# A change to a kernel

A Trainium2 kernel in raw Bass. Each change is traced through the code before it is run; then its result is given, and at the end why.

## The inputs

From the reference program:

~~~python
kernel_name = 'mk_cond_resid_d4_seqx_r4_1e3813'
~~~

The reference program's inputs, by name, type and shape:

~~~text
x: float32 [16, 256, 256]
cond_1024: float32 [16, 256]
L0_cond_Wx: float32 [256, 256]
L0_cond_Wh: float32 [256, 256]
L0_cond_b: float32 [256]
L1_cond_Wx: float32 [256, 1024]
L1_cond_Wh: float32 [256, 1024]
L1_cond_b: float32 [1024]
L2_cond_gate_w: float32 [768, 4]
L2_cond_gate_b: float32 [4]
L2_cond_time_w: float32 [256, 8]
L2_cond_time_b: float32 [8]
L2_cond_ew1: float32 [4, 256, 1024]
L2_cond_eb1: float32 [4, 1024]
L2_cond_ew2: float32 [4, 1024, 256]
L2_cond_eb2: float32 [4, 256]
L2_cond_sw1: float32 [256, 1024]
L2_cond_sb1: float32 [1024]
L2_cond_sw2: float32 [1024, 256]
L2_cond_sb2: float32 [256]
L3_cond_base_up: float32 [256, 256]
L3_cond_base_down: float32 [256, 256]
L3_cond_ln_gamma: float32 [256]
L3_cond_ln_beta: float32 [256]
L3_cond_W1: float32 [256, 256]
L3_cond_bias1: float32 [256]
L3_cond_W2: float32 [256, 8192]
L3_cond_bias2: float32 [8192]
~~~

## The kernel

This version passes the check below. Parts that the changes do not touch are left out, as marked.

~~~python
from contextlib import ExitStack
import concourse.bass as bass
from concourse import mybir
F32 = mybir.dt.float32
F16 = mybir.dt.float16
I32 = mybir.dt.int32
ALU = mybir.AluOpType
ACT = mybir.ActivationFunctionType
AX_X = mybir.AxisListType.X
P = 128
B, T, D = 16, 256, 256
C = D // P
U = 16
NB = T // U
G = 8
E = 4
SHARED = E
F = 1024
M = F // P
R = 8
K3 = 3 * R
Q = 4
HI, LO = 0, 1
S_RNN = 64.0
S_LSTM = 64.0
S_W1 = 256.0
S_W2 = 256.0
S_AD = 64.0
S_LOW = 8.0
HEAD, WRIST = T // 3, 2 * (T // 3)
SEGMENTS = [(0, HEAD), (HEAD, WRIST), (WRIST, T)]
FO_TILES = [2, 3, 4, 5]
IG_TILES = [0, 1, 6, 7]
def build_program(nc, a, out, scratch):
    ctx = ExitStack()
    with ctx:
        def sb(name, shape, dt):
            return ctx.enter_context(nc.sbuf_tensor(name, shape, dt))
        def sem(name):
# ... lines 40 to 54 stand in the diff
        id64 = sb("id64", [P, P], F16)
        XR = seq[:, 10240:11264].rearrange("p (h c t b) -> p h c t b", h=2, c=C, t=U)
# ... lines 57 to 104 left out
        st = sb("st", [B, 4], F32)
        lnwb = GH[0:B].rearrange("b i h n -> b (i h n)").bitcast(F32)
        gamma, beta = lnwb[:, 0:D], lnwb[:, D:2 * D]
        lnT = sb("lnT", [P, C, B], F32)
# ... lines 109 to 141 stand in the diff
            pe_fo pe_ig a_fo a_ig v_fc v_ig v_c2 v_cell a_tc v_hh v_h2 v_hl v_x2
            pe_h a_g v_gh v_gl pe_d pe_y v_y
            pe_mod v_seg v_oh v_wm v_idx v_ln a_ln v_route v_own p_b1 p_bias pe_w2 v_low pe_row a_row v_row
            pe_ad v_ad v_x3 pe_e0 pe_e1 v_e0 v_e1 a_e0 a_e1 v_w0 v_w1 a_x3 p_x3
# ... lines 146 to 179 stand in the diff
            for b in range(3):
# ... lines 181 to 186 left out
        @block.sync
# ... lines 188 to 227 stand in the diff
                sp.dma_start(out[bass.ds(b, 1), :, :].rearrange("o (k p) d -> p (o k) d", p=P),
                             y4[:, slot]).then_inc(s[f"st_out{slot}"], 16)
            def step(b, slot, prev, this, next1, next2):
                if next2:
                    sp.wait_ge(s["pe_e1"], b + 1)
# ... lines 233 to 241 left out
        def _(pool):
# ... lines 243 to 310 left out
            def x3_lo(b, slot):
                pool.wait_ge(s["a_x3"], b + 1)
                x = X[:, :, bass.ds(b, 1), :].rearrange("p c o t -> p c (o t)")
                TT(X3[:, slot, LO], x, X3[:, slot, HI], ALU.subtract).then_inc(s["p_x3"], 1)
            x3_lo(0, 0)
            adapter_steps(pool, step)
# ... lines 317 to 337 stand in the diff
                for dst, src in small:
# ... lines 339 to 369 stand in the diff
                act.wait_ge(s["pe_r"], n + 1)
# ... lines 371 to 373 left out
                nc.scalar.activation(RH[:, r % 2, HI], z, ACT.Tanh, scale=1 / S_RNN).then_inc(s["a_rh"], 1)
# ... lines 375 to 383 left out
            def lstm_cell(blk, u):
                n = blk * U + u
                act.wait_ge(s["v_c2"], n + 1)
                nc.scalar.activation(tc[:], c2[:], ACT.Tanh, scale=0.5).then_inc(s["a_tc"], 1)
            def gelu(tile, m, scale, bias, banks):
                act.wait_ge(s["pe_h"], tile + 1)
# ... lines 390 to 398 stand in the diff
                        rnn_step(it + 1, u)
                    lstm_cell(it, u)
                    if not first:
# ... lines 402 to 409 stand in the diff
                gelu(NB * M + m, m, 1 / S_W1, sb1[:, m:m + 1], HB)
                if m == 1:
# ... lines 412 to 421 stand in the diff
                    j = n % (2 * M)
# ... lines 423 to 463 left out
        def _(dve):
# ... lines 465 to 479 left out
            dve.wait_ge(s["ld_cond"], 16)
# ... lines 481 to 484 left out
            link(V.reduce_sum(st[:, 2:3], sq[:, :], AX_X))
# ... lines 486 to 492 stand in the diff
            V.tensor_copy(condT[:].rearrange("p c b -> p (c b)"), bank[4][:, 0:C * B]).then_inc(s["v_cond"], 1)
            dve.wait_ge(s["pe_cond"], 2)
            V.tensor_copy(lnT[:].rearrange("p c b -> p (c b)"), bank[4][:, C * B:2 * C * B]).then_inc(s["v_cond"], 1)
            dve.wait_ge(s["v_cond"], 2)
            flat = condT[:].rearrange("p c b -> p (c b)")
# ... lines 498 to 502 left out
            V.tensor_tensor(lasth(LH, LO), cond2[:], lasth(LH, HI), ALU.subtract).then_inc(s["v_cond"], 1)
            dve.wait_ge(s["ld_bias"], 64)
            dve.wait_ge(s["v_const"], 3)
            for lo, hi_, scale in ((0, 3 * D, S_LSTM), (3 * D, 4 * D, 2 * S_LSTM), (4 * D, 5 * D, S_RNN)):
                link(V.tensor_scalar(bias_hi[:, lo:hi_], bias_rows[:, lo:hi_], scale, None, ALU.mult))
                link(V.tensor_copy(bias_pad[0:1, lo:hi_], bias_hi[0:1, lo:hi_]))
# ... lines 509 to 527 stand in the diff
                c, part_ = piece % C, piece // C
                src = X[:, c, :, bass.ds(blk * U, U)]
                dst = [XR[:, h, c].rearrange("p t b -> p b t") for h in (HI, LO)]
                if part_ == 0:
                    V.tensor_copy(dst[HI], src).then_inc(s["v_xr"], 1)
                else:
                    dve.wait_ge(s["v_xr"], blk * 4 + 2)
                    V.tensor_tensor(dst[LO], src, dst[HI], ALU.subtract).then_inc(s["v_xr"], 1)
# ... lines 536 to 558 left out
            def lstm_step(blk, u):
# ... lines 560 to 578 left out
                V.scalar_tensor_tensor(hh, to, 1.0, tc[:], ALU.add, ALU.mult).then_inc(s["v_hh"], 1)
                if not isinstance(n, int) or n > 0:
                    dve.wait_ge(s["v_x2"], n)
                V.scalar_tensor_tensor(h2[:], to, 1.0, tc[:], ALU.add, ALU.mult).then_inc(s["v_h2"], 1)
                dve.wait_ge(s["v_h2"], n + 1)
                dve.wait_ge(s["v_hh"], n + 1)
# ... lines 585 to 597 stand in the diff
            def cut_sums(h):
                if h == HI:
                    dve.wait_ge(s["v_x2p"], 2 * (NB - 1))
# ... lines 601 to 614 left out
            def means2():
# ... lines 616 to 619 left out
                V.tensor_scalar(silu[:], silu[:], 0.25, None, ALU.mult).then_inc(s["v_seg"], 1)
            def modulation():
                dve.wait_ge(s["pe_mod"], 1)
                bias = time_b[:, :].rearrange("p (j o) -> p j o", o=1).to_broadcast([P, 2 * E, B])
                link(V.tensor_tensor(mod[:], zg[:, E:3 * E], bias, ALU.add))
                link(V.tensor_scalar(mod[:, 0:E], mod[:, 0:E], 1.0, None, ALU.add))
# ... lines 626 to 632 stand in the diff
                        extras[u]()
                    if not first:
                        if u == 0:
                            for k in range(3):
                                split_x2(it - 1, k)
# ... lines 638 to 643 stand in the diff
                        split_x(it + 2, (u - 3) // 2)
# ... lines 645 to 651 stand in the diff
            dve.wait_ge(s["v_x2"], T)
            for k in (2, 0, 1):
                split_x2(NB - 1, k)
            dve.wait_ge(s["v_sum"], NB)
# ... lines 656 to 717 left out
            for k in range(2):
# ... lines 719 to 735 stand in the diff
            V.tensor_scalar(down, down, S_AD, None, ALU.mult).then_inc(s["v_ad"], 1)
            def routed_split(i, n):
                split_g((NB + 1) * M + i * (4 * M) + n, n)
            def routed_out(b, k, seg):
                lo, hi_ = SEGMENTS[seg]
# ... lines 741 to 797 left out
        def _(pe):
# ... lines 799 to 809 left out
            last.then_inc(s["pe_cond"], 1)
            pe.wait_ge(s["v_ln"], 2)
            pe.wait_ge(s["v_cond"], 1)
            for c in range(C):
                last = nc.tensor.transpose(bank[4][:, (C + c) * B:(C + c + 1) * B], ln[:, c * P:(c + 1) * P],
# ... lines 815 to 836 stand in the diff
                    z = RB[:, m * 256:(m + 1) * 256]
# ... lines 838 to 890 left out
            def hidden(tile, w, x, bank_, free):
                free()
                for c in range(C):
                    last = three(bank_[:, 0:256], lambda h: w(h, c), lambda h: x(h, c), c == 0, c == C - 1)
                last.then_inc(s["pe_h"], 1)
            def down_(tile, j, w, first, last_, ybank):
                pe.wait_ge(s["v_gl"], tile + 1)
                for c in range(C):
                    last = three(ybank[:, c * 256:(c + 1) * 256], lambda h: w(h, c),
                                 lambda h: GH[:, j % 4, h], first and c == 0, last_)
                last.then_inc(s["pe_d"], 1)
            def shared_hidden(blk, m):
                tile = blk * M + (M + m)
                def free():
# ... lines 905 to 930 stand in the diff
                for e in range(2 * E):
                    for c in range(C):
                        last = MM(bank[4][:, (E + e) * B:(E + e + 1) * B], time_w[:, c, e:e + 1].to_broadcast([P, P]),
                                  silu[:, c * B:(c + 1) * B], start=(e == 0 and c == 0), stop=(c == C - 1),
                                  skip_group_check=True)
                last.then_inc(s["pe_mod"], 1)
            def logits():
                pe.wait_ge(s["v_gate"], 1)
                for e in range(E):
                    for f in range(6):
                        rhs = gate_in[:, f // 2, (f % 2) * B:(f % 2 + 1) * B]
# ... lines 942 to 957 stand in the diff
                    if not last:
                        rnn_step(it + 1, u)
                    elif u == 12:
                        modulation()
                    if u < 8:
                        if u == 0:
                            pe.wait_ge(s["p_x1l"], it * U + U)
                        lstm_x(1, u)
                    elif not last:
                        if u == 8:
                            pe.wait_ge(s["p_x1l"], it * U + (U + G))
                        lstm_x(0, u - 8)
                    if not first:
                        for kind, m in FILL[u]:
                            if kind == "h":
# ... lines 973 to 982 stand in the diff
            block_steps(NB - 1, False, True, False)
            for j in range(M + 2):
                if j < M:
                    shared_hidden(NB - 1, j)
                if j == 0:
# ... lines 988 to 1000 stand in the diff
                for kk in range(C):
                    last = nc.tensor.transpose(bank[5][:, l * 256 + kk * P:l * 256 + (kk + 1) * P],
# ... lines 1003 to 1018 stand in the diff
                k, m = j // M, j % M
# ... lines 1020 to 1026 stand in the diff
                experts = [[expert_of(b, k) for k in range(2)] for b in batches]
# ... lines 1028 to 1091 left out
_order += [("d", M - 2), ("d", M - 1)]
# ... lines 1093 to 1099 stand in the diff
def kernel(**inputs):
# ... lines 1101 to 1105 left out
    for name, value in inputs.items():
        v = _np.ascontiguousarray(value)
# ... lines 1108 to 1114 stand in the diff
~~~

## The check

Each version is built for the chip and then run in the instruction-level simulator with its race detector on. The run must end, and the outputs must be finite and agree with the reference within bounds. A version can fail by a data race, a semaphore race, a deadlock, NaN or inf, wrong values, a read of memory that it has not written, or a refusal by the build. The simulator fills memory that was never written with NaN and refuses most reads of bytes that still belong to an earlier tile.

## Change 1, to the kernel above

~~~diff
--- before.py
+++ after.py
@@ -40,15 +40,19 @@
             return ctx.enter_context(nc.semaphore(name))
         X = sb("X", [P, C, B, T], F32)
         XHL = sb("XHL", [P, 2, C, B, T], F16)
-        WE1 = sb("WE1", [P, E + 1, 2, C, F], F16)
-        WE2 = sb("WE2", [P, E + 1, 2, M, D], F16)
+        WE = sb("WE", [P, 2 * (E + 1), 2, C * F], F16)
+        SW1 = WE[:, 2 * SHARED].rearrange("p h (c f) -> p h c f", c=C)
+        SW2 = WE[:, 2 * SHARED + 1].rearrange("p h (m d) -> p h m d", m=M)
         seq = sb("seq", [P, 12288], F16)
         LW = seq[:, 0:8192].rearrange("p (h w c n) -> p h w c n", h=2, w=2, c=C)
         RW = seq[:, 8192:10240].rearrange("p (h w c n) -> p h w c n", h=2, w=2, c=C)
         stage = [sb(f"stage{i}", [P, 2048], F32) for i in range(2)]
-        brow = WE2[0:64, E - 1].rearrange("p h m d -> p (h m d)")
+        brow = WE[0:64, 2 * SHARED].rearrange("p h n -> p (h n)")
         bias_rows = brow[:, 0:2 * 5 * D].bitcast(F32)
         bias_hi = brow[:, 10 * D:15 * D]
+        before_sw2 = WE[:, 2 * SHARED + 1].rearrange("p h n -> p (h n)").bitcast(F32)
+        rnn_raw = before_sw2[:, 0:2 * C * D].rearrange("p (w c n) -> p w c n", w=2, c=C)
+        AW1 = before_sw2[:, 2 * C * D:3 * C * D].rearrange("p (c n) -> p c n", c=C)
         bias_pad = sb("bias_pad", [P, 5 * D], F16)
         ones_pad = sb("ones_pad", [P, 256], F16)
         idf = sb("idf", [P, P], F32)
@@ -109,33 +113,35 @@
         bias1 = sb("bias1", [P, C], F32)
         hidT = sb("hidT", [P, C, B], F32)
         bias2 = sb("bias2", [P, Q * C, R], F32)
-        AW1 = WE1[:, E - 1, HI].rearrange("p c f -> p (c f)")[:, 0:2 * C * D].bitcast(F32).rearrange(
-            "p (c n) -> p c n", c=C)
         bank = [ctx.enter_context(nc.psum_tensor(f"bank{i}", [P, 512], F32)) for i in range(8)]
         FO, IG = bank[0:2], bank[2:4]
         RB, HB, YB = bank[4], bank[5:7], bank[7]
         mid_bank = [bank[0:2], bank[6:8]]
-        xin = XHL[:].rearrange("p h c b t -> p (h c b t)").bitcast(F32).rearrange("p (n d) -> p n d", d=D)
-        dead = seq[:, 0:8192].bitcast(F32)
-        w2_stage = [seq[:, 4096 * i:4096 * (i + 1)].bitcast(F32).rearrange("p (k n) -> p k n", k=C) for i in range(3)]
+        xhl_flat = XHL[:].rearrange("p h c b t -> p (h c b t)")
+        xin = xhl_flat.bitcast(F32).rearrange("p (s b d) -> p s b d", s=2, b=B)
+        w2_in = [WE[:, g].rearrange("p h n -> p (h n)").bitcast(F32).rearrange("p (c n) -> p c n", c=C)
+                 for g in range(Q * C)]
+        lowT = xhl_flat[:, 2048:4096].bitcast(F32).rearrange("p (g b r) -> p g b r", g=Q * C, b=B)
+        rows = [[XHL[:, h, k, 0:4, P:2 * P] for k in range(2)] for h in (HI, LO)]
+        dead = stage[0]
         down, up, upT = [dead[:, i * C * D:(i + 1) * C * D].rearrange("p (c n) -> p c n", c=C) for i in range(3)]
-        lowT = stage[0][:, 0:Q * D].rearrange("p (g b r) -> p g b r", g=Q * C, b=B)
-        rows = stage[1][:, 0:Q * D].bitcast(F16).rearrange("p (h q d) -> p h q d", h=2, q=Q)
         spare = stage[1][:, Q * D:]
         before = spare[:, 0:256].rearrange("p (j e b) -> p j e b", j=E, e=E)
         wprod = spare[:, 256:640].rearrange("p (k e s b) -> p k e s b", k=2, e=E, s=3)
         tmp_bm = spare[:, 640:896].rearrange("p (k b m) -> p k b m", k=2, b=B)
         tmp_y = spare[:, 896:992].rearrange("p (c n) -> p c n", c=C)
-        low = [stage[0][0:K3, Q * D + 512 * i:Q * D + 512 * (i + 1)].bitcast(F16) for i in range(2)]
-        adead = WE1[:].rearrange("p e h c f -> p (e h c f)")
+        low = [stage[1][0:K3, 512 * i:512 * (i + 1)].bitcast(F16) for i in range(2)]
+        adead = WE[:].rearrange("p j h n -> p (j h n)")
         weff = adead[:, 0:4096].rearrange("p (s q h c n) -> p s q h c n", s=2, q=2, h=2, c=C)
         X3 = adead[:, 4096:6144].rearrange("p (s h c t) -> p s h c t", s=2, h=2, c=C)
         MH = adead[:, 6144:8192].rearrange("p (s h c t) -> p s h c t", s=2, h=2, c=C)
-        fdead = WE2[:].rearrange("p e h m d -> p (e h m d)").bitcast(F32)
+        fdead = adead[:, 8192:16384].bitcast(F32)
         weff_f = fdead[:, 0:2048].rearrange("p (s q c n) -> p s q c n", s=2, q=2, c=C)
         mid = fdead[:, 2048:3072].rearrange("p (s c t) -> p s c t", s=2, c=C)
         y4 = fdead[:, 3072:4096].rearrange("p (s k d) -> p s k d", s=2, k=2)
-        names = """ld_stage0 ld_stage1 ld_x ld_small ld_cond ld_bias ld_w2_0 ld_w2_1 ld_w2_2 ld_updown ld_low0 ld_low1 st_scratch st_out0 st_out1
+        names = """ld_stage0 ld_stage1 ld_small ld_first ld_cond ld_bias ld_rnn
+            ld_x0 ld_x1 ld_x2 ld_x3 ld_x4 ld_x5 ld_x6 ld_x7
+            ld_w2_0 ld_w2_1 ld_w2_2 ld_w2_3 ld_w2_4 ld_w2_5 ld_w2_6 ld_w2_7 ld_updown ld_low0 ld_low1 st_scratch st_out0 st_out1
             a_whi v_wlo g_const v_const pe_x a_x v_x
             pe_cond v_cond a_cond v_gate pe_gate a_gate v_xr v_x2p v_sum
             pe_rx pe_r a_rh  p_rlo p_x1 p_x1h p_x1l
@@ -146,34 +152,30 @@
             pe_id pe_mid a_mid v_mid pe_out a_out""".split()
         s = {n: sem(n) for n in names}
         block = ctx.enter_context(nc.Block())
-        def weight_jobs():
-            wide = lambda x: x.rearrange("(c p) n -> p c n", p=P)
-            jobs = []
-            jobs.append(([(lambda st: st[:, 0:512].rearrange("p (c n) -> p c n", c=C), wide(a["L0_cond_Wx"])),
-                          (lambda st: st[:, 512:1024].rearrange("p (c n) -> p c n", c=C), wide(a["L0_cond_Wh"]))],
-                         [(lambda st: st[:, 0:1024], S_RNN,
-                           *[RW[:, h].rearrange("p w c n -> p (w c n)") for h in (HI, LO)])]))
-            for w, name, scale in ((0, "L1_cond_Wx", S_LSTM), (1, "L1_cond_Wh", S_LSTM / 2)):
-                four = lambda st: st[:, :].rearrange("p (c n) -> p c n", c=C)
-                jobs.append(([(four, wide(a[name]))],
-                             [(lambda st: st[:, :].rearrange("p (c n) -> p c n", c=C)[:, :, 0:3 * D], scale,
-                               *[LW[:, h, w, :, 0:3 * D] for h in (HI, LO)]),
-                              (lambda st: st[:, :].rearrange("p (c n) -> p c n", c=C)[:, :, 3 * D:], 2 * scale,
-                               *[LW[:, h, w, :, 3 * D:] for h in (HI, LO)])]))
-            for e in [SHARED, *range(E)]:
-                w1 = a["L2_cond_sw1"] if e == SHARED else a["L2_cond_ew1"][e]
-                w2 = a["L2_cond_sw2"] if e == SHARED else a["L2_cond_ew2"][e]
-                jobs.append(([(lambda st: st[:, :].rearrange("p (c n) -> p c n", c=C), wide(w1))],
-                             [(lambda st: st[:, :], S_W1,
-                               *[WE1[:, e, h].rearrange("p c n -> p (c n)") for h in (HI, LO)])]))
-                jobs.append(([(lambda st: st[:, :].rearrange("p (m n) -> p m n", m=M), wide(w2))],
-                             [(lambda st: st[:, :], S_W2,
-                               *[WE2[:, e, h].rearrange("p m n -> p (m n)") for h in (HI, LO)])]))
-            return jobs
-        JOBS = weight_jobs()
-        pieces_after = [sum(len(j[1]) for j in JOBS[:n + 1]) for n in range(len(JOBS))]
-        def loads_after(n):
-            return 16 * sum(len(JOBS[i][0]) for i in range(n % 2, n + 1, 2))
+        PIECE = 256
+        N_RNN, N_LSTM, N_MATRIX = 1, 16, 8
+        LSTM_SPLIT = N_RNN + N_LSTM
+        SHARED_SPLIT = LSTM_SPLIT + 2 * N_MATRIX
+        ALL_SPLIT = SHARED_SPLIT + 2 * E * N_MATRIX
+        def rnn_piece():
+            flat = lambda t: t.rearrange("p w c n -> p (w c n)")
+            return flat(rnn_raw), S_RNN, flat(RW[:, HI]), flat(RW[:, LO])
+        def lstm_piece(i):
+            w, c, gate = i // 8, i // 4 % 2, i % 4
+            scale = (S_LSTM, S_LSTM / 2)[w] * (2 if gate == 3 else 1)
+            at = slice(gate * D, (gate + 1) * D)
+            return (stage[w][:, (i % 8) * PIECE:(i % 8 + 1) * PIECE], scale, LW[:, HI, w, c, at], LW[:, LO, w, c, at])
+        def shared_piece(i):
+            w, at = i // N_MATRIX, slice(i % N_MATRIX * PIECE, (i % N_MATRIX + 1) * PIECE)
+            j = 2 * SHARED + w
+            return stage[w][:, at], (S_W1, S_W2)[w], WE[:, j, HI, at], WE[:, j, LO, at]
+        def expert_piece(j, i):
+            at = slice(i * PIECE, (i + 1) * PIECE)
+            part_ = lambda h: WE[:, bass.ds(j, 1), h, at].rearrange("p o n -> p (o n)")
+            return stage[0][:, at], S_W1, part_(HI), part_(LO)
+        EXPERT_WINDOWS = (3, 5, 7, 9, 11, 13, 14, 15)
+        def x_tiles(half, i):
+            return X[:, i % C, 4 * (i // C):4 * (i // C) + 4, half * P:(half + 1) * P]
         def in_slot(b, slot):
             return b * 8 + (16 - 8 * slot)
         def adapter_steps(engine, step):
@@ -188,40 +190,54 @@
         def _(sp):
             with nc.allow_non_contiguous_dma(reason="small tables, once"):
                 sp.dma_start(cond[:, :], a["cond_1024"]).then_inc(s["ld_cond"], 16)
-                for n, (loads, _) in enumerate(JOBS):
-                    if n >= 2:
-                        sp.wait_ge(s["v_wlo"], pieces_after[n - 2])
-                    for view, src in loads:
-                        sp.dma_start(view(stage[n % 2]), src).then_inc(s[f"ld_stage{n % 2}"], 16)
-                    if n == 0:
-                        sp.wait_ge(s["g_const"], 3)
-                        for row in (0, 32):
-                            sp.dma_start(bias_rows[row:row + 1, 0:4 * D],
-                                         a["L1_cond_b"].rearrange("(a n) -> a n", a=1)).then_inc(s["ld_bias"], 16)
-                            sp.dma_start(bias_rows[row:row + 1, 4 * D:5 * D],
-                                         a["L0_cond_b"].rearrange("(a n) -> a n", a=1)).then_inc(s["ld_bias"], 16)
-                w2 = a["L3_cond_W2"].rearrange("(k p) n -> p k n", p=P)
+                wide = lambda w: w.rearrange("(c p) n -> p c n", p=P)
+                def load_x(half, quarter):
+                    some = slice(4 * quarter, 4 * quarter + 4)
+                    sp.dma_start(xin[:, half, some, :], a["x"][some, half * P:(half + 1) * P, :].rearrange("b t d -> t b d")
+                                 ).then_inc(s[f"ld_x{half * 4 + quarter}"], 16)
+                for quarter in range(4):
+                    load_x(0, quarter)
+                for w, name in enumerate(("L0_cond_Wx", "L0_cond_Wh")):
+                    sp.dma_start(rnn_raw[:, w], wide(a[name])).then_inc(s["ld_rnn"], 16)
+                sp.wait_ge(s["g_const"], 3)
+                for row in (0, 32):
+                    sp.dma_start(bias_rows[row:row + 1, 0:4 * D],
+                                 a["L1_cond_b"].rearrange("(a n) -> a n", a=1)).then_inc(s["ld_bias"], 16)
+                    sp.dma_start(bias_rows[row:row + 1, 4 * D:5 * D],
+                                 a["L0_cond_b"].rearrange("(a n) -> a n", a=1)).then_inc(s["ld_bias"], 16)
+                for w, name in enumerate(("L1_cond_Wx", "L1_cond_Wh")):
+                    sp.dma_start(stage[w][:, :].rearrange("p (c n) -> p c n", c=C), wide(a[name])
+                                 ).then_inc(s[f"ld_stage{w}"], 16)
+                for quarter in range(4):
+                    load_x(1, quarter)
                 for g in range(Q * C):
-                    if g == 0:
-                        sp.wait_ge(s["pe_ig"], T)
-                        sp.wait_ge(s["v_hl"], T)
-                    if g >= 3:
-                        sp.wait_ge(s["pe_w2"], g - 2)
-                    sp.dma_start(w2_stage[g % 3], w2[:, :, g * 1024:(g + 1) * 1024]).then_inc(s[f"ld_w2_{g % 3}"], 16)
-                sp.wait_ge(s["pe_w2"], Q * C)
+                    sp.dma_start(w2_in[g], wide(a["L3_cond_W2"])[:, :, g * 1024:(g + 1) * 1024]
+                                 ).then_inc(s[f"ld_w2_{g}"], 16)
+                sp.wait_ge(s["v_wlo"], N_RNN + N_LSTM // 2)
+                sp.dma_start(stage[0][:, :].rearrange("p (c n) -> p c n", c=C), wide(a["L2_cond_sw1"])
+                             ).then_inc(s["ld_stage0"], 16)
+                sp.wait_ge(s["v_wlo"], LSTM_SPLIT)
+                sp.dma_start(stage[1][:, :].rearrange("p (m n) -> p m n", m=M), wide(a["L2_cond_sw2"])
+                             ).then_inc(s["ld_stage1"], 16)
+                for j in range(2 * E):
+                    sp.wait_ge(s["v_wlo"], SHARED_SPLIT + j * N_MATRIX if j else LSTM_SPLIT + N_MATRIX)
+                    src = a[("L2_cond_ew1", "L2_cond_ew2")[j % 2]][j // 2]
+                    sp.dma_start(stage[0][:, :].rearrange("p (c n) -> p c n", c=(C, M)[j % 2]), wide(src)
+                                 ).then_inc(s["ld_stage0"], 16)
+                    if j == 0:
+                        sp.wait_ge(s["a_row"], 2)
+                        sp.wait_ge(s["v_row"], 2)
+                        for q in range(Q):
+                            for place, h in enumerate((HI, LO, HI) if q in LEFT else (HI, HI, LO)):
+                                row = rows[h][q // 2][:, q % 2 * 2:q % 2 * 2 + 2, :]
+                                dst = scratch[place, :, q, :].rearrange("n (i d) -> n i d", i=2)
+                                sp.dma_start(dst, row).then_inc(s["st_scratch"], 16)
+                sp.wait_ge(s["v_wlo"], ALL_SPLIT)
                 for dst, name in ((down, "L3_cond_base_down"), (up, "L3_cond_base_up")):
-                    sp.dma_start(dst, a[name].rearrange("(c p) n -> p c n", p=P)).then_inc(s["ld_updown"], 16)
-                sp.wait_ge(s["a_row"], 2)
-                sp.wait_ge(s["v_row"], 2)
-                n_scratch = 0
-                for q in range(Q):
-                    for place, h in enumerate((HI, LO, HI) if q in LEFT else (HI, HI, LO)):
-                        for_b = scratch[:, place * R:(place + 1) * R, q, :]
-                        sp.dma_start(for_b, rows[:, h, q, :]).then_inc(s["st_scratch"], 16)
-                        n_scratch += 1
-                sp.wait_ge(s["st_scratch"], 16 * n_scratch)
+                    sp.dma_start(dst, wide(a[name])).then_inc(s["ld_updown"], 16)
+                sp.wait_ge(s["st_scratch"], N_SCRATCH)
             def load_low(b, slot):
-                sp.dma_start(low[slot], scratch[bass.ds(b, 1), :, :, :].rearrange("o r q d -> (o r) (q d)")
+                sp.dma_start(low[slot], scratch[:, bass.ds(b * R, R), :, :].rearrange("h r q d -> h r (q d)")
                              ).then_inc(s[f"ld_low{slot}"], 16)
             def store_out(b, slot):
                 sp.wait_ge(s["a_out"], b * 2 + 2)
@@ -317,21 +333,20 @@
         @block.scalar
         def _(act):
             act.sem_inc(s["a_g"], M)
-            for b in range(B):
-                act.dma_start(xin[8 * b:8 * b + 8, :, :], a["x"][b].rearrange("(n t) d -> t n d", t=8)
-                              ).then_inc(s["ld_x"], 16)
             with nc.allow_non_contiguous_dma(reason="small tables, once"):
                 cols = lambda name, k: a[name].rearrange("(m p) -> p m", p=P)
+                for dst, src in ((gamma[:, :], a["L3_cond_ln_gamma"].partition_broadcast(B)),
+                                 (beta[:, :], a["L3_cond_ln_beta"].partition_broadcast(B)),
+                                 (bias1[:, :], cols("L3_cond_bias1", C)),
+                                 (AW1[:, :, :], a["L3_cond_W1"].rearrange("(c p) n -> p c n", p=P))):
+                    act.dma_start(dst, src).then_inc(s["ld_first"], 16)
                 small = [(sb1[:, :], cols("L2_cond_sb1", M)), (sb2[:, :], cols("L2_cond_sb2", C)),
-                         (bias1[:, :], cols("L3_cond_bias1", C)),
                          (gate_w[:, :, :], a["L2_cond_gate_w"].rearrange("(f p) e -> p f e", p=P)),
                          (time_w[:, :, :], a["L2_cond_time_w"].rearrange("(c p) e -> p c e", p=P)),
                          (gate_b[:, :], a["L2_cond_gate_b"].partition_broadcast(P)),
                          (time_b[:, :], a["L2_cond_time_b"].partition_broadcast(P)),
                          (bias2[:, :, :], a["L3_cond_bias2"].rearrange("(g p r) -> p g r", p=P, r=R)),
-                         (gamma[:, :], a["L3_cond_ln_gamma"].partition_broadcast(B)),
-                         (beta[:, :], a["L3_cond_ln_beta"].partition_broadcast(B)),
-                         (AW1[:, :, :], a["L3_cond_W1"].rearrange("(c p) n -> p c n", p=P))]
+                         ]
                 small += [(eb1[:, e, :], a["L2_cond_eb1"][e].rearrange("(m p) -> p m", p=P)) for e in range(E)]
                 small += [(eb2[:, e, :], a["L2_cond_eb2"][e].rearrange("(m p) -> p m", p=P)) for e in range(E)]
                 assert len(small) == N_SMALL
@@ -339,31 +354,27 @@
                     act.dma_start(dst, src).then_inc(s["ld_small"], 16)
             act.wait_ge(s["v_ln"], 1)
             nc.scalar.activation(st[:, 1:2], st[:, 3:4], ACT.Sqrt).then_inc(s["a_ln"], 1)
-            done = 0
-            for n, (_, pieces) in enumerate(JOBS):
-                act.wait_ge(s[f"ld_stage{n % 2}"], loads_after(n))
-                for view, scale, hi, _lo in pieces:
-                    if n == len(JOBS) - 2:
-                        act.wait_ge(s["pe_cond"], 3)
-                    if n == len(JOBS) - 1:
-                        act.wait_ge(s["v_const"], 4)
-                    nc.scalar.activation(hi, view(stage[n % 2]), ACT.Copy, scale=scale).then_inc(s["a_whi"], 1)
-                if n == 2:
-                    for j in range(NB):
-                        act.wait_ge(s["pe_x"], j + 1)
-                        src = bank[2 + j % 2][:, 0:256].rearrange("p (n b t) -> p b n t", n=2, b=B)
-                        nc.scalar.activation(X[:, 1, :, j * 16:(j + 1) * 16].rearrange("p b (n t) -> p b n t", n=2),
-                                             src, ACT.Copy).then_inc(s["a_x"], 1)
             for m in range(C):
                 if m == 0:
                     act.wait_ge(s["pe_cond"], 3)
-                    act.wait_ge(s["ld_small"], 16 * N_SMALL)
+                    act.wait_ge(s["ld_first"], 16 * N_FIRST)
                 nc.scalar.activation(hidT[:, m, :], bank[4][:, 64 + m * B:64 + (m + 1) * B], ACT.Gelu,
                                      bias=bias1[:, m:m + 1]).then_inc(s["a_cond"], 1)
             act.wait_ge(s["v_cond"], 1)
             nc.scalar.preload_act_table_set(GELU_TANH_SET)
             nc.scalar.activation(tcond[:, :], condT[:, :, :].rearrange("p c b -> p (c b)"), ACT.Tanh, scale=0.5
                                  ).then_inc(s["a_cond"], 1)
+            def weight_hi(piece):
+                view, scale, hi, _lo = piece
+                nc.scalar.activation(hi, view, ACT.Copy, scale=scale).then_inc(s["a_whi"], 1)
+            def x_first_half(i):
+                act.wait_ge(s["pe_x"], i + 1)
+                nc.scalar.activation(x_tiles(0, i), bank[i % 4][:, :].rearrange("p (b t) -> p b t", b=4), ACT.Copy
+                                     ).then_inc(s["a_x"], 1)
+            for i in range(0, 8, 2):
+                x_first_half(i)
+            act.wait_ge(s["ld_rnn"], 32)
+            weight_hi(rnn_piece())
             def rnn_step(blk, r):
                 n = blk * U + r
                 z = RB[:, :].rearrange("p (m t b) -> p m t b", m=C, t=U)[:, :, r, :]
@@ -390,9 +401,15 @@
                 act.wait_ge(s["v_gl"], tile - 1)
                 nc.scalar.activation(gel[:, m % 2, :], banks[m % len(banks)][:, 0:256], ACT.Gelu_apprx_tanh,
                                      scale=scale, bias=bias).then_inc(s["a_g"], 1)
+            piece = 0
             for r in range(U):
                 rnn_step(0, r)
-            def block_steps(it, first, last):
+                for _ in range(LSTM_PIECES[r]):
+                    if piece % 8 == 0:
+                        act.wait_ge(s[f"ld_stage{piece // 8}"], 16)
+                    weight_hi(lstm_piece(piece))
+                    piece += 1
+            def block_steps(it, first, last, matrix=False):
                 for u in range(U):
                     lstm_gates(it, u)
                     if not last:
@@ -402,8 +419,29 @@
                         for kind, m in FILL[u]:
                             if kind == "h":
                                 gelu(it * M + m, m, 1 / S_W1, sb1[:, m:m + 1], HB)
+                    if first:
+                        if u % N_MATRIX == 0:
+                            act.wait_ge(s[f"ld_stage{u // N_MATRIX}"], 32)
+                        if u == 0:
+                            act.wait_ge(s["v_const"], 4)
+                        weight_hi(shared_piece(u))
+                        if u in ROW_WINDOWS:
+                            row_hi(ROW_WINDOWS.index(u))
+                    if matrix and u in EXPERT_WINDOWS:
+                        i = EXPERT_WINDOWS.index(u)
+                        if i == 0:
+                            act.wait_ge(s["ld_stage0"], it * 16 + 32)
+                        weight_hi(expert_piece(it - 1, i))
+            def row_hi(k):
+                act.wait_ge(s["pe_row"], k + 1)
+                if k == 0:
+                    act.wait_ge(s["pe_x"], 16)
+                nc.scalar.activation(rows[HI][k], bank[(7, 5)[k]][:, :].rearrange("p (i d) -> p i d", i=4),
+                                     ACT.Copy, scale=S_LOW).then_inc(s["a_row"], 1)
             block_steps(0, True, False)
-            with act.Fori(1, NB - 1) as it:
+            with act.Fori(1, 2 * E + 1) as it:
+                block_steps(it, False, False, matrix=True)
+            with act.Fori(2 * E + 1, NB - 1) as it:
                 block_steps(it, False, False)
             block_steps(NB - 1, False, True)
             for m in range(M):
@@ -412,10 +450,6 @@
                     act.wait_ge(s["v_gate"], 2)
                     nc.scalar.activation(pr[:], lg[:], ACT.Exp).then_inc(s["a_gate"], 1)
                     nc.scalar.preload_act_table_set(GELU_TANH_SET)
-            for k in range(2):
-                act.wait_ge(s["pe_row"], k + 1)
-                nc.scalar.activation(rows[:, HI, 2 * k:2 * k + 2, :].rearrange("p q d -> p (q d)"), bank[2 + k][:, :],
-                                     ACT.Copy, scale=S_LOW).then_inc(s["a_row"], 1)
             act.wait_ge(s["p_b1"], 2 * E - 1)
             with act.Fori(0, B // 2) as i:
                 for n in range(4 * M):
@@ -486,7 +520,7 @@
             V.tensor_scalar(st[:, 3:4], st[:, 2:3], 1.0 / D, 1e-5, ALU.mult, ALU.add).then_inc(s["v_ln"], 1)
             dve.wait_ge(s["a_ln"], 1)
             link(V.reciprocal(st[:, 0:1], st[:, 1:2]))
-            dve.wait_ge(s["ld_small"], 16 * N_SMALL)
+            dve.wait_ge(s["ld_first"], 16 * N_FIRST)
             link(V.scalar_tensor_tensor(ln[:, :], ln[:, :], st[:, 0:1], gamma[:, :], ALU.mult, ALU.mult))
             V.tensor_tensor(ln[:, :], ln[:, :], beta[:, :], ALU.add).then_inc(s["v_ln"], 1)
             dve.wait_ge(s["pe_cond"], 1)
@@ -509,19 +543,17 @@
                 link(V.scalar_tensor_tensor(bias_pad[32:33, lo:hi_], bias_rows[32:33, lo:hi_], scale,
                                             bias_hi[32:33, lo:hi_], ALU.mult, ALU.subtract))
             V.drain().then_inc(s["v_const"], 1)
-            hi_n = 0
-            for n, (_, pieces) in enumerate(JOBS):
-                for view, scale, hi, lo in pieces:
-                    hi_n += 1
-                    dve.wait_ge(s["a_whi"], hi_n)
-                    V.scalar_tensor_tensor(lo, view(stage[n % 2]), scale, hi, ALU.mult, ALU.subtract
-                                           ).then_inc(s["v_wlo"], 1)
-                if n == 2:
-                    for j in range(NB):
-                        dve.wait_ge(s["pe_x"], j + 1)
-                        src = bank[j % 2][:, 0:256].rearrange("p (n b t) -> p b n t", n=2, b=B)
-                        V.tensor_copy(X[:, 0, :, j * 16:(j + 1) * 16].rearrange("p b (n t) -> p b n t", n=2),
-                                      src).then_inc(s["v_x"], 1)
+            def weight_lo(n, piece):
+                view, scale, hi, lo = piece
+                dve.wait_ge(s["a_whi"], n + 1)
+                V.scalar_tensor_tensor(lo, view, scale, hi, ALU.mult, ALU.subtract).then_inc(s["v_wlo"], 1)
+            def x_out(half, i):
+                dve.wait_ge(s["pe_x"], half * 8 + i + 1)
+                V.tensor_copy(x_tiles(half, i), bank[i % 4][:, :].rearrange("p (b t) -> p b t", b=4)
+                              ).then_inc(s["v_x"], 1)
+            for i in range(1, 8, 2):
+                x_out(0, i)
+            weight_lo(0, rnn_piece())
             xcb = X[:].rearrange("p c b t -> p (c b) t")
             xhl = XHL[:].rearrange("p h c b t -> p h (c b) t")
             def split_x(blk, piece):
@@ -585,13 +617,21 @@
                 V.tensor_tensor(hl, h2[:], hh, ALU.subtract).then_inc(s["v_hl"], 1)
                 dve.wait_ge(s["p_x1"], n * 2 + 2)
                 V.scalar_tensor_tensor(x, h2[:], 0.5, x, ALU.mult, ALU.add).then_inc(s["v_x2"], 1)
-            dve.wait_ge(s["a_x"], NB)
-            dve.wait_ge(s["v_x"], NB)
+            dve.wait_ge(s["a_x"], 4)
+            dve.wait_ge(s["v_x"], 4)
             for k in range(4):
                 split_x(0, k)
-            dve.wait_ge(s["pe_rx"], 1)
-            for k in range(4):
-                split_x(1, k)
+            piece = 0
+            for r in range(U):
+                for _ in range(LSTM_PIECES[r]):
+                    weight_lo(N_RNN + piece, lstm_piece(piece))
+                    piece += 1
+                if r in X_STEPS:
+                    x_out(1, r - X_STEPS[0])
+                if r == 1:
+                    dve.wait_ge(s["pe_rx"], 1)
+                if r in (1, 2, 3, 4):
+                    split_x(1, r - 1)
             cut = [HEAD // U, WRIST // U]
             spans = [(cut[0] * U, HEAD), (HEAD, cut[0] * U + U), (cut[1] * U, WRIST), (WRIST, cut[1] * U + U)]
             counts = [T, T - (WRIST - HEAD), T - HEAD]
@@ -626,7 +666,26 @@
             zg = bank[4][:, 0:12 * B].rearrange("p (j b) -> p j b", b=B)
             extras = {3: lambda: cut_sums(HI), 5: lambda: cut_sums(LO), 7: seg_sums, 8: seg_sums2, 9: means,
                       10: means2, 13: modulation}
-            def block_steps(it, first, last, xr):
+            def add_bias(g):
+                z = bank[5 + g // 4][:, (g % 4) * P:(g % 4 + 1) * P].rearrange("p (r b) -> p r b", r=R)
+                bias = bias2[:, g, :].rearrange("p (r o) -> p r o", o=1).to_broadcast([P, R, B])
+                V.tensor_tensor(lowT[:, g].rearrange("p b r -> p r b"), z, bias, ALU.add).then_inc(s["v_low"], 1)
+            def row_lo(k):
+                dve.wait_ge(s["a_row"], k + 1)
+                V.scalar_tensor_tensor(rows[LO][k], bank[(7, 5)[k]][:, :].rearrange("p (i d) -> p i d", i=4),
+                                       S_LOW, rows[HI][k], ALU.mult, ALU.subtract).then_inc(s["v_row"], 1)
+            def first_block(u):
+                for k in range(2):
+                    if u in BIAS_WINDOWS[k]:
+                        i = BIAS_WINDOWS[k].index(u)
+                        if i == 0:
+                            dve.wait_ge(s["pe_w2"], 4 * (k + 1))
+                            dve.wait_ge(s["ld_small"], 16 * N_SMALL)
+                        add_bias(4 * k + 2 * i)
+                        add_bias(4 * k + 2 * i + 1)
+                if u in ROW_WINDOWS:
+                    row_lo(ROW_WINDOWS.index(u))
+            def block_steps(it, first, last, xr, matrix=False):
                 for u in range(U):
                     lstm_step(it, u)
                     if last and u in extras:
@@ -638,6 +697,12 @@
                         for kind, m in FILL[u]:
                             if kind == "h":
                                 split_g(it * M + m, m)
+                    if first:
+                        weight_lo(LSTM_SPLIT + u, shared_piece(u))
+                        first_block(u)
+                    if matrix and u in EXPERT_WINDOWS:
+                        i = EXPERT_WINDOWS.index(u)
+                        weight_lo((it - 1) * N_MATRIX + (SHARED_SPLIT + i), expert_piece(it - 1, i))
                     if xr and u in (3, 5, 7, 9):
                         if u == 3:
                             dve.wait_ge(s["pe_rx"], it + 2)
@@ -645,7 +710,10 @@
                 if not first:
                     add_y(it - 1)
             block_steps(0, True, False, True)
-            with dve.Fori(1, NB - 2) as it:
+            with dve.Fori(1, 2 * E + 1) as it:
+                block_steps(it, False, False, True, matrix=True)
+            dve.wait_ge(s["st_scratch"], N_SCRATCH)
+            with dve.Fori(2 * E + 1, NB - 2) as it:
                 block_steps(it, False, False, True)
             block_steps(NB - 2, False, False, False)
             block_steps(NB - 1, False, True, False)
@@ -719,17 +787,6 @@
                 free(V.reduce_sum(wslot[:, k], wprod[:, k].rearrange("p e s b -> p s b e"), AX_X))
             dve.wait_ge(s["v_own"], own[0])
             add_y(NB - 1)
-            for g in range(Q * C):
-                if g % 4 == 0:
-                    dve.wait_ge(s["pe_w2"], g + 4)
-                z = bank[g // 4][:, (g % 4) * P:(g % 4 + 1) * P].rearrange("p (r b) -> p r b", r=R)
-                bias = bias2[:, g, :].rearrange("p (r o) -> p r o", o=1).to_broadcast([P, R, B])
-                V.tensor_tensor(lowT[:, g].rearrange("p b r -> p r b"), z, bias, ALU.add).then_inc(s["v_low"], 1)
-            for k in range(2):
-                dve.wait_ge(s["a_row"], k + 1)
-                V.scalar_tensor_tensor(rows[:, LO, 2 * k:2 * k + 2, :].rearrange("p q d -> p (q d)"), bank[2 + k][:, :],
-                                       S_LOW, rows[:, HI, 2 * k:2 * k + 2, :].rearrange("p q d -> p (q d)"),
-                                       ALU.mult, ALU.subtract).then_inc(s["v_row"], 1)
             dve.wait_ge(s["pe_ad"], 1)
             V.tensor_scalar(upT[:].rearrange("p c n -> p (c n)"), bank[5][:, :], S_AD, None, ALU.mult
                             ).then_inc(s["v_ad"], 1)
@@ -815,22 +872,28 @@
                                            idf[0:B, 0:B])
             last.then_inc(s["pe_cond"], 1)
             pe.wait_ge(s["v_cond"], 2)
-            pe.wait_ge(s["ld_small"], 16 * N_SMALL)
+            pe.wait_ge(s["ld_first"], 16 * N_FIRST)
             for m in range(C):
                 for c in range(C):
                     last = MM(bank[4][:, 64 + m * B:64 + (m + 1) * B], AW1[:, c, m * P:(m + 1) * P], lnT[:, c, :],
                               start=(m == 0 and c == 0), stop=(c == C - 1), skip_group_check=True)
             last.then_inc(s["pe_cond"], 1)
-            pe.wait_ge(s["ld_x"], 16 * B)
-            for j in range(NB):
-                if j >= 2:
-                    pe.wait_ge(s["a_x"], j - 1)
-                    pe.wait_ge(s["v_x"], j - 1)
-                for c in range(C):
-                    for n in range(2):
-                        last = nc.tensor.transpose(bank[2 * c + j % 2][:, n * P:(n + 1) * P],
-                                                   xin[:, 2 * j + n, c * P:(c + 1) * P], idf[:])
+            def transpose_x(half, i):
+                if i % C == 0:
+                    pe.wait_ge(s[f"ld_x{half * 4 + i // C}"], 16)
+                if half == 0 and i >= 4:
+                    pe.wait_ge(s["v_x" if i % 2 else "a_x"], (i - 4) // 2 + 1)
+                elif half == 1 and i < 4:
+                    pe.wait_ge(s["v_x"], 4)
+                    pe.wait_ge(s["a_x"], 4)
+                elif half == 1:
+                    pe.wait_ge(s["v_x"], 4 + i - 3)
+                for k in range(4):
+                    last = nc.tensor.transpose(bank[i % 4][:, k * P:(k + 1) * P],
+                                               xin[:, half, 4 * (i // C) + k, (i % C) * P:(i % C + 1) * P], idf[:])
                 last.then_inc(s["pe_x"], 1)
+            for i in range(8):
+                transpose_x(0, i)
             def rnn_x(blk):
                 pe.wait_ge(s["v_xr"], blk * 4 + 4)
                 for m in range(C):
@@ -905,26 +968,49 @@
                     if m == 0:
                         pe.wait_ge(s["v_x2p"], blk * 2 + 2)
                     pe.wait_ge(s["a_g"], tile - 1)
-                hidden(tile, lambda h, c: WE1[:, SHARED, h, c, m * P:(m + 1) * P],
+                hidden(tile, lambda h, c: SW1[:, h, c, m * P:(m + 1) * P],
                        lambda h, c: XHL[:, h, c, :, bass.ds(blk * U, U)], HB[m % 2], free)
             def shared_down(blk, m):
                 if m == 0:
                     pe.wait_ge(s["v_y"], blk + 1)
-                down_(blk * M + (M + m), m, lambda h, c: WE2[:, SHARED, h, m, c * P:(c + 1) * P],
+                down_(blk * M + (M + m), m, lambda h, c: SW2[:, h, m, c * P:(c + 1) * P],
                       m == 0, m == M - 1, YB)
-            pe.wait_ge(s["v_wlo"], pieces_after[2])
+            def low_rank(n):
+                g = n // 2
+                if n % 2 == 0:
+                    pe.wait_ge(s[f"ld_w2_{g}"], 16)
+                for r in range(n % 2 * 4, n % 2 * 4 + 4):
+                    z = bank[5 + g // 4][:, (g % 4) * P + r * B:(g % 4) * P + (r + 1) * B]
+                    for c in range(C):
+                        last = MM(z, w2_in[g][:, c, r:8 * P:R], hidT[:, c, :], start=(g % 4 == r == c == 0),
+                                  stop=(c == C - 1), skip_group_check=True)
+                if n % 2 == 1:
+                    last.then_inc(s["pe_w2"], 1)
+            def transpose_low(k):
+                pe.wait_ge(s["v_low"], 4 * (k + 1))
+                for g in range(4 * k, 4 * k + 4):
+                    last = nc.tensor.transpose(bank[(7, 5)[k]][:, (g % 4) * P:(g % 4 + 1) * P],
+                                               lowT[:, g].rearrange("p b r -> p (b r)"), idf[:])
+                last.then_inc(s["pe_row"], 1)
+            pe.wait_ge(s["v_wlo"], N_RNN)
             pe.wait_ge(s["v_const"], 4)
             pe.wait_ge(s["v_cond"], 3)
             pe.wait_ge(s["a_cond"], 2)
             rnn_x(0)
+            low_piece = iter(range(2 * Q * C))
             for r in range(U):
                 rnn_step(0, r)
+                if r in X_STEPS:
+                    transpose_x(1, r - X_STEPS[0])
+                elif r > X_STEPS[-1]:
+                    low_rank(next(low_piece))
             pe.wait_ge(s["a_rh"], U)
             rnn_x(1)
             pe.wait_ge(s["p_x1l"], U)
+            pe.wait_ge(s["v_wlo"], LSTM_SPLIT)
+            pe.wait_ge(s["v_x"], 12)
             for i in range(8):
                 lstm_x(0, i)
-            pe.wait_ge(s["v_wlo"], pieces_after[4])
             def modulation():
                 pe.wait_ge(s["v_seg"], 1)
                 pe.wait_ge(s["a_rh"], T)
@@ -942,16 +1028,6 @@
                         last = MM(bank[4][:, e * B:(e + 1) * B], gate_w[:, f, e:e + 1].to_broadcast([P, P]), rhs,
                                   start=False, stop=(f == 5), skip_group_check=True)
                 last.then_inc(s["pe_gate"], 1)
-            def low_rank(g):
-                pe.wait_ge(s[f"ld_w2_{g % 3}"], 16 * (g // 3 + 1))
-                if g == 0:
-                    pe.wait_ge(s["a_ig"], T)
-                for r in range(R):
-                    z = bank[g // 4][:, (g % 4) * P + r * B:(g % 4) * P + (r + 1) * B]
-                    for c in range(C):
-                        last = MM(z, w2_stage[g % 3][:, c, r:8 * P:R], hidT[:, c, :], start=(g % 4 == r == c == 0),
-                                  stop=(c == C - 1), skip_group_check=True)
-                last.then_inc(s["pe_w2"], 1)
             def block_steps(it, first, last, rx):
                 for u in range(U):
                     lstm_step(it, u)
@@ -973,10 +1049,18 @@
                                 shared_hidden(it - 1, m)
                             else:
                                 shared_down(it - 1, m)
+                    if first:
+                        for n in low_piece:
+                            low_rank(n)
+                            break
+                        if u in TRANSPOSE_WINDOWS:
+                            transpose_low(TRANSPOSE_WINDOWS.index(u))
                 if rx:
                     pe.wait_ge(s["a_rh"], it * U + 2 * U)
                     rnn_x(it + 2)
             block_steps(0, True, False, True)
+            pe.wait_ge(s["v_wlo"], SHARED_SPLIT)
+            pe.wait_ge(s["v_row"], 2)
             with pe.Fori(1, NB - 2) as it:
                 block_steps(it, False, False, True)
             block_steps(NB - 2, False, False, False)
@@ -988,13 +1072,6 @@
                     logits()
                 if j >= 2:
                     shared_down(NB - 1, j - 2)
-                    low_rank(j - 2)
-            for g in range(Q * C):
-                pe.wait_ge(s["v_low"], g + 1)
-                last = nc.tensor.transpose(bank[2 + g // 4][:, (g % 4) * P:(g % 4 + 1) * P],
-                                           lowT[:, g].rearrange("p b r -> p (b r)"), idf[:])
-                if g % 4 == 3:
-                    last.then_inc(s["pe_row"], 1)
             pe.wait_ge(s["ld_updown"], 32)
             pe.wait_ge(s["a_g"], (NB + 1) * M)
             for l in range(C):
@@ -1003,16 +1080,14 @@
                                                up[:, kk, l * P:(l + 1) * P], idf[:])
             last.then_inc(s["pe_ad"], 1)
             pe.wait_ge(s["v_idx"], 1)
-            pe.wait_ge(s["v_wlo"], pieces_after[-1])
-            pe.wait_ge(s["v_row"], 2)
-            w1 = WE1[:].rearrange("p e h c f -> p (e h c f)")
-            w2 = WE2[:].rearrange("p e h m d -> p (e h m d)")
+            pe.wait_ge(s["v_wlo"], ALL_SPLIT)
+            we = WE[:].rearrange("p j h n -> p (j h n)")
             def expert_of(b, k):
                 return pe.value_load(idx[0:1, k, bass.ds(b, 1)], min_val=0, max_val=E - 1)
             def routed_hidden(b, j, expert):
                 m = j % M
                 tile = (NB + 1) * M + b * (2 * M) + j
-                hidden(tile, lambda h, c: w1[:, bass.ds(expert * (2 * C * F) + ((h * C + c) * F + m * P), P)],
+                hidden(tile, lambda h, c: we[:, bass.ds(expert * (4 * C * F) + ((h * C + c) * F + m * P), P)],
                        lambda h, c: XHL[:, h, c, bass.ds(b, 1), :].rearrange("p o t -> p (o t)"),
                        bank[j % 4], lambda: pe.wait_ge(s["a_g"], tile - 3))
             def routed_down(b, j, expert):
@@ -1020,7 +1095,7 @@
                 if m == 0:
                     pe.wait_ge(s["v_x3"], b * 6 + 3 + 3 * k)
                 down_((NB + 1) * M + b * (2 * M) + j, j,
-                      lambda h, c: w2[:, bass.ds(expert * (2 * M * D) + ((h * M + m) * D + c * P), P)],
+                      lambda h, c: we[:, bass.ds(expert * (4 * M * D) + (((2 + h) * M + m) * D + c * P), P)],
                       m == 0, m == M - 1, [YB, bank[6]][k])
             def routed_pair(i, last):
                 batches = [i * 2, i * 2 + 1]
@@ -1093,7 +1168,13 @@
 FILL = [[] for _ in range(U)]
 for _n, _job in enumerate(_order):
     FILL[min(_n + 1, U - 1)].append(_job)
-N_SMALL = 19
+N_SCRATCH = 16 * Q * 3
+N_FIRST, N_SMALL = 4, 15
+LSTM_PIECES = [0, 0, 2, 2] + [1] * 12
+X_STEPS = list(range(4, 12))
+BIAS_WINDOWS = ((5, 6), (12, 13))
+TRANSPOSE_WINDOWS = (7, 14)
+ROW_WINDOWS = (8, 15)
 LEFT = (1, 2)
 GELU_TANH_SET = "gelu_apprx_tanh_and_others"
 GELU_SET = "gelu_and_others"
@@ -1108,7 +1189,7 @@
         arrays[f"in_{name}"] = v
         aps[name] = nc.dram_tensor(f"in_{name}", v.shape, mybir.dt.from_np(v.dtype), kind="ExternalInput").ap()
     out = nc.dram_tensor("out", (B, T, D), F32, kind="ExternalOutput").ap()
-    scratch = nc.dram_tensor("scratch", (B, K3, Q, D), F16, kind="Internal").ap()
+    scratch = nc.dram_tensor("scratch", (3, B * R, Q, D), F16, kind="Internal").ap()
     build_program(nc, aps, out, scratch)
     r = _run(nc, [arrays], core_ids=[0])
     return r.results[0]["out"]
~~~

### Trace

1. Hunks in order.
 - WE [P,10,2,2048] F16 replaces WE1 and WE2 (80 KiB per partition either way). SW1 is j=8 and SW2 is j=9. `brow` lies in j=8; `rnn_raw` and AW1 lie in j=9.
 - `xin` becomes [p,2,16,256]. `w2_in[g]` is WE[:, g]. `lowT` and `rows` move into XHL, `dead` to stage[0], `low` to stage[1], and adead/fdead to j=0..3.
 - New semaphores: ld_first, ld_rnn, ld_x0..7, ld_w2_3..7.
 - The job list becomes pieces of 256 columns. The sync queue is reordered and scratch becomes (3,B*R,Q,D).
 - Scalar: ld_first, x tiles, then weight pieces inside steps. Vector: the same plus `first_block`.
 - PE: `transpose_x`, `low_rank` on banks 5 and 6, `transpose_low` on banks 7 and 5, and new expert offsets. Constants follow.

2. Do the counts match? ld_first has 4 DMAs, against N_FIRST=4. The small list is 7+4+4=15, against N_SMALL=15. LSTM_PIECES sums to 0+0+2+2+12=16. v_wlo reaches 1, 17, 33, 97, matching N_RNN, LSTM_SPLIT, SHARED_SPLIT and ALL_SPLIT. EXPERT_WINDOWS has 8 entries for blocks 1..8, giving 64 pieces. st_scratch gets 12 DMAs, 192 = 16*4*3.

3. x tiles, half 0. PE tile 4 (bank 0) waits `a_x` 1, scalar's tile 0. Tile 5 waits `v_x` 1, vector's tile 1. Tile 7 waits `v_x` 2, tile 3. In half 1, tiles 0..3 wait v_x 4 and a_x 4, all of half 0. Tile 4 waits v_x 5, the read of half-1 tile 0, and tile 7 waits v_x 8. `lstm_x(0, i)` takes banks 0 and 2, and `lstm_x(1, u)` later banks 1 and 3, only after `pe.wait_ge(s["v_x"], 12)`, which is 4+8. No bank is rewritten under a reader.

4. Layout. xin[t, half, 4*(i//C)+k, (i%C)*P..] transposed gives [d,t], and x_tiles writes X[:, i%C, 4*(i//C)+k, half*P..]. They agree. The first split_x waits a_x 4 and v_x 4. Blocks 0..7 lie in half 0. Block 8 comes long after x_out(1,7) at r=11, and PE's v_x 12 wait sits between.

5. Can the prelude deadlock? Vector at r=4 waits pe_x 9, and PE issues it after rnn_step(0,4). PE's transpose_x(1,4) at r=8 waits v_x 5, given by vector at r=4. Vector's pieces wait a_whi, which scalar issues after its tanh of the same r, and that waits only for PE and the pool. At r=1 vector waits pe_rx 1. PE's rnn_x(0) needs v_wlo 1 and v_xr 4, both earlier on vector. No cycle shows in the printed lines. The pool's waits are left out.

6. stage reuse. lstm pieces 0..7 read stage[0]; the sw1 load waits v_wlo 9. Pieces 8..15 read stage[1]; sw2 waits 17. Expert j=0 waits 25, after the eight sw1 pieces. j=1 waits 41, after expert matrix 0. Scalar waits ld_stage0 at it*16+32; it=1 gives 48, the third load, and it=8 gives 160, the tenth. Each vector piece waits its own a_whi, so v_wlo also covers the scalar read.

7. j=8 overlay: bias_rows take F16 0..2559 and bias_hi 2560..3839 of 4096. Scalar first overwrites at block 0, u=0, after `act.wait_ge(s["v_const"], 4)`. The last vector reader drains before that increment. Closed.

8. j=9 overlay: rnn_raw is F32 0..1023, the HI half; AW1 is 1024..1535, in the LO half. Scalar writes HI at u=8 after ld_stage1 32, whose DMA follows v_wlo 17, past vector's rnn read. Vector's LO write follows scalar's a_whi, and scalar had waited pe_cond 3, so AW1 is dead.

9. low rank. PE runs n=0..3 at r=12..15 and n=4..15 at u=0..11. n=7 completes g=3 at u=3 (pe_w2=4), before vector's u=5. n=15 comes at u=11 (pe_w2=8), before vector's u=12. v_low is 4 after u=6, for PE at u=7. v_low is 8 after u=13, for u=14. Scalar's row_hi at u=8 and u=15 wait pe_row 1 and 2. These waits look backwards in the window order. Bank 5 is overwritten by transpose_low(1) after v_low 8, so its bias reads are finished. Vector reads a row bank only after a_row. The start flag falls on the first matmul of each bank alone, and the groups use disjoint columns, as the Trainium skill's PSUM page requires.

10. XHL overlays. xin half 0 is h=0 and half 1 is h=1. lowT is F16 2048..4095: h=0, c=0, b 8..15. rows use b 0..3, t 128..255, so they are disjoint from lowT. Vector writes lowT after waiting pe_x 16 at r=11; row_hi waits pe_x 16 itself. split_x2(0) hits lowT's columns in block 1, after row_lo(1), which waits a_row 2 and hence pe_row 2. split_x2(8) touches t=128 at it=9, after `dve.wait_ge(s["st_scratch"], N_SCRATCH)`. Closed.

11. Would the pool write x1 halves into XHL while xin half 1 is live? Its lines are left out. seq still has 11264..12287 free beside XR, exactly one block of hi and lo. Nothing printed puts x1 in XHL.

12. w2_in against experts: scalar writes j=0 in block 1 after pe_row 2, which needs v_low 8 and pe_w2 8. Closed.

13. Removed waits. Scalar no longer waits ld_small, yet sb1 is first used in block 1. Vector waited ld_small at u=5, and scalar's `v_c2` waits follow it. PE's gate_w use is later still. PE's `a_ig` T wait is gone, but PE waits `a_g` (NB+1)*M before routed work on banks 0..3. That gelu stands behind the gates in scalar's strict FIFO.

14. Banks 5..7 in block 1: PE waits `v_row` 2, after both row reads and all bias reads, and v_wlo 33 for SW1/SW2.

15. Scratch: transposed partitions are (b r) and columns p; q = g//2 = 2k+i//2 matches rows[h][q//2] and its pair of i. load_low reads [3,8,1024] into [24,1024]. The old store also paired [16,8,256] with [128,256], so differing ranks of equal count built. Row order h*8+r is the old order.

16. Expert offsets: 4*C*F = 8192 = two j. W2 begins at 2*M*D = 4096. The highest index, 3*8192+8191, stays inside 40960. S_W1 equals S_W2, so one scale serves both.

17. adead j=1 (X3, MH) formerly overlaid expert w1 and is now expert 0's w2. The waits guarding the first adapter writes are left out. fdead already overlaid w2, so that phase had to follow the routed downs for some writes; whether X3 does is not printed.

18. up/down enter stage[0] after v_wlo 97. low uses stage[1] F32 0..1023, below `spare` at 1024.

19. Weighed: no printed line yields a fault. The riskiest new access is rows in XHL under later splits, closed by the st_scratch wait before block 9. What remains is the unseen guard on X3 and the pool's waits. A pass is the forecast.

Verdict before the run: it passes the check (chance of passing: 82 in 100).

### Result

The version passed the check.

## Why change 1 passed

A near version failed with a data race:

~~~text
RaceCondition: Single-core race (core 0)
WRITE(stage0) without proper synchronization with prior op WRITE(stage0) that updates ld_stage0 to 48, but this WRITE only waited on ld_stage0 >= 32. Both are SDMA packets (numbered per (queue, engine) ring, over the whole run, in the order their producers registered them): prior is packets on HWDGE queue of SP (qSPDynamicHW) engines 0,1,2,3,4,5,6,7,8,9,10,11,12,13,14,15 (#27 on engine 0); current is packets on HWDGE queue of SP (qSPDynamicHW) engines 0,1,2,3,4,5,6,7,8,9,10,11,12,13,14,15 (#40 on engine 0): same ring (engine 0), but no packet from #27 up to (not including) #40 carries DMB or W [cut]
[cut]
~~~

From that version to this one:

~~~diff
--- before.py
+++ after.py
@@ -221,5 +221,5 @@
                              ).then_inc(s["ld_stage1"], 16)
                 for j in range(2 * E):
-                    sp.wait_ge(s["v_wlo"], SHARED_SPLIT + (j - 1) * N_MATRIX if j else LSTM_SPLIT + N_MATRIX)
+                    sp.wait_ge(s["v_wlo"], SHARED_SPLIT + j * N_MATRIX if j else LSTM_SPLIT + N_MATRIX)
                     src = a[("L2_cond_ew1", "L2_cond_ew2")[j % 2]][j // 2]
                     sp.dma_start(stage[0][:, :].rearrange("p (c n) -> p c n", c=(C, M)[j % 2]), wide(src)
~~~

The easiest break is the reuse of `stage[0]` for the eight expert matrices. Load j goes out behind `sp.wait_ge(s["v_wlo"], SHARED_SPLIT + j * N_MATRIX if j else LSTM_SPLIT + N_MATRIX)`. For j=1 that is 33+8=41. Vector's 41st `v_wlo` follows its own `a_whi` wait. Scalar raised that `a_whi` only after `act.wait_ge(s["ld_stage0"], it * 16 + 32)`, which is 48 at it=1. So load j=0 has landed, and both engines have read all of it, before load j=1 starts.

The near version had `(j - 1) * N_MATRIX`, so j=1 waited only for 33. The RNN, LSTM and shared pieces together reach that count (1+16+16) without any expert piece, and their waits on `ld_stage0` go no higher than 32. The message says exactly this: the prior WRITE of `stage0` raises `ld_stage0` to 48, while the new WRITE only waited on 32. The message itself says that being on the same ring does not order the two. The DMA page agrees: on one queue a later DMA's write is not ordered after an earlier DMA's write, and only the full completion count shows that the data has landed. In that version the new matrix could also overwrite pieces that scalar and vector had yet to read (not run apart from the reported pair).

On a chip. No chip run of this version is shown, and a pass in the simulator leaves that open.

The trace in hindsight. The forecast was right. Step 6 decided it: it counts `ld_stage0` 48 for the third load and gives "j=1 waits 41, after expert matrix 0", which is the line where the near version differs. Its other counts hold too: 9, 17, 25, and 160 for the tenth load. One detail of step 1 is false: not every piece has 256 columns, since `rnn_piece` is a single piece of 1024 columns (2*C*D). Nothing in the verdict rests on it. Step 11 rests on a guess: the printed lines do not show that the rest of `seq` is "free". Steps 5 and 17 leave the pool's waits and the guard on the first X3 writes to left-out lines. The result settles those doubts for the simulator's check only.

To carry over. When one staging buffer is refilled in a loop, compute the wait of each refill by hand and check that it covers the last reader of the load just before it, and so that load's landing; being on the same DMA queue does not order two writes.
